# Rescheduled start-up, layer-norm statistics and final output projection in the attention stage of a cross-attention plus MoE kernel

A Trainium2 kernel in raw Bass, reviewed for correctness before it was run.

## The reference

~~~python
import numpy as np
import jax
import jax.numpy as jnp
def _softmax(x, axis=-1):
    return jax.nn.softmax(x, axis=axis)
def _gelu(x):
    return jax.nn.gelu(x, approximate=True)
def _silu(x):
    return jax.nn.silu(x)
def _sigmoid(x):
    return jax.nn.sigmoid(x)
def _layernorm(x, axis=-1, eps=1e-05):
    m = jnp.mean(x, axis=axis, keepdims=True)
    v = jnp.var(x, axis=axis, keepdims=True)
    return (x - m) / jnp.sqrt(v + eps)
def _scatter_add(tgt, idx, src, axis=0):
    return tgt.at[idx].add(src)
def _segment_sum(src, seg, n):
    return jax.ops.segment_sum(src, seg, n)
kernel_name = 'mk_xattn_ffn_d1_seqx_r4_12fd47'
def setup_inputs(seed: int=0):
    np.random.seed(seed)
    _w = jnp.asarray
    def _rec_inputs():
        import jax
        import jax.numpy as jnp
        _rk = jax.random.key(seed)
        x = 7.22e-05 + 1 * jax.random.normal(jax.random.fold_in(_rk, 1), (8, 256, 512), jnp.float32)
        _lenS = 256 - jax.random.randint(jax.random.fold_in(_rk, 7), (8,), 0, max(1, 256 // 4) + 1, jnp.int32)
        _lenS2 = 256 - jax.random.randint(jax.random.fold_in(_rk, 8), (8,), 0, max(1, 256 // 4) + 1, jnp.int32)
        _ctx_2048P = jax.random.normal(jax.random.fold_in(_rk, 11), (8, 16, 512), jnp.float32)
        _ctx_2048c = jax.random.dirichlet(jax.random.fold_in(_rk, 511), 0.3 * jnp.ones((16,), jnp.float32), (8, 256))
        _ctx_2048t = jnp.einsum('bsk,bkd->bsd', _ctx_2048c, _ctx_2048P)
        _ctx_2048t = _ctx_2048t * jax.lax.rsqrt(jnp.mean(jnp.square(_ctx_2048t)) + 1e-12) * 0.953939
        ctx_2048 = 4.13588e-05 + 0.999923 * (_ctx_2048t + 0.3 * jax.random.normal(jax.random.fold_in(_rk, 611), (8, 256, 512), jnp.float32))
        return (x, ctx_2048)
    x, ctx_2048 = _rec_inputs()
    def _L0_xattn_setup():
        import jax, jax.numpy as jnp
        import numpy as np
        N_HEADS = 16
        K_CH = 256 // N_HEADS
        SCALE = 1.0 / np.sqrt(K_CH)
        key = jax.random.key(seed)
        ks = jax.random.split(key, 10)
        B, C, T = (4, 256, 512)
        Cout = 256
        xavier = lambda k, o, i: jax.random.uniform(k, (o, i), jnp.float32, -1.0, 1.0) * np.sqrt(6.0 / (o + i))
        return {'x': jax.random.normal(ks[0], (B, C, T), jnp.float32), 'c': jax.random.normal(ks[1], (B, C, T), jnp.float32), 'Wq': xavier(ks[2], C, C), 'bq': jnp.zeros((C,), jnp.float32), 'Wk': xavier(ks[3], C, C), 'bk': jnp.zeros((C,), jnp.float32), 'Wv': xavier(ks[4], C, C), 'bv': jnp.zeros((C,), jnp.float32), 'Wo': xavier(ks[5], Cout, C), 'bo': jnp.zeros((Cout,), jnp.float32)}
    _L0_xattn_all = _L0_xattn_setup()
    _L0_xattn_in = {k: v for k, v in _L0_xattn_all.items() if k in ('Wq', 'bq', 'Wk', 'bk', 'Wv', 'bv', 'Wo', 'bo')}
    del _L0_xattn_all
    def _L0_ffn_setup():
        import jax, jax.numpy as jnp
        import numpy as np
        B, S, H = (2, 512, 512)
        FFN = 256
        E = 8
        TOP_K = 2
        key = jax.random.key(seed)
        ks = jax.random.split(key, 5)
        scale = 0.02
        hidden_states = jax.random.normal(ks[0], (B, S, H), dtype=jnp.float32)
        Wg = jax.random.normal(ks[1], (E, H), dtype=jnp.float32) * scale
        W1 = jax.random.normal(ks[2], (E, FFN, H), dtype=jnp.float32) * scale
        W3 = jax.random.normal(ks[3], (E, FFN, H), dtype=jnp.float32) * scale
        W2 = jax.random.normal(ks[4], (E, H, FFN), dtype=jnp.float32) * scale
        bias = jnp.zeros((E,), dtype=jnp.float32)
        return {'hidden_states': hidden_states, 'Wg': Wg, 'W1': W1, 'W2': W2, 'W3': W3, 'bias': bias}
    _L0_ffn_all = _L0_ffn_setup()
    _L0_ffn_in = {k: v for k, v in _L0_ffn_all.items() if k in ('Wg', 'W1', 'W2', 'W3', 'bias')}
    del _L0_ffn_all
    return {'x': x, 'ctx_2048': ctx_2048, 'L0_xattn_Wq': _L0_xattn_in['Wq'], 'L0_xattn_bq': _L0_xattn_in['bq'], 'L0_xattn_Wk': _L0_xattn_in['Wk'], 'L0_xattn_bk': _L0_xattn_in['bk'], 'L0_xattn_Wv': _L0_xattn_in['Wv'], 'L0_xattn_bv': _L0_xattn_in['bv'], 'L0_xattn_Wo': _L0_xattn_in['Wo'], 'L0_xattn_bo': _L0_xattn_in['bo'], 'L0_ffn_Wg': _L0_ffn_in['Wg'], 'L0_ffn_W1': _L0_ffn_in['W1'], 'L0_ffn_W2': _L0_ffn_in['W2'], 'L0_ffn_W3': _L0_ffn_in['W3'], 'L0_ffn_bias': _L0_ffn_in['bias']}
def reference(x, ctx_2048, L0_xattn_Wq, L0_xattn_bq, L0_xattn_Wk, L0_xattn_bk, L0_xattn_Wv, L0_xattn_bv, L0_xattn_Wo, L0_xattn_bo, L0_ffn_Wg, L0_ffn_W1, L0_ffn_W2, L0_ffn_W3, L0_ffn_bias):
    import jax
    import jax.numpy as jnp
    def _L0_xattn_ref(x, c, Wq, bq, Wk, bk, Wv, bv, Wo, bo):
        import jax, jax.numpy as jnp
        import numpy as np
        N_HEADS = 16
        K_CH = 256 // N_HEADS
        SCALE = 1.0 / np.sqrt(K_CH)
        B, C, T = x.shape
        H, K = (N_HEADS, K_CH)
        q = jnp.einsum('oc,bct->bot', Wq, x) + bq[None, :, None]
        k = jnp.einsum('oc,bct->bot', Wk, c) + bk[None, :, None]
        v = jnp.einsum('oc,bct->bot', Wv, c) + bv[None, :, None]
        q = q.reshape(B, H, K, T)
        k = k.reshape(B, H, K, -1)
        v = v.reshape(B, H, K, -1)
        scores = jnp.einsum('bhkt,bhks->bhts', q, k) * SCALE
        p = jax.nn.softmax(scores, axis=-1)
        out = jnp.einsum('bhts,bhks->bhkt', p, v)
        out = out.reshape(B, H * K, T)
        return jnp.einsum('oc,bct->bot', Wo, out) + bo[None, :, None]
    def _L0_ffn_ref(hidden_states, Wg, W1, W2, W3, bias):
        import jax, jax.numpy as jnp
        import numpy as np
        B, S, H = (2, 512, 512)
        FFN = 256
        E = 8
        TOP_K = 2
        bsz, seq_len, hidden_dim = hidden_states.shape
        x = hidden_states.reshape(-1, hidden_dim)
        router_logits = x @ Wg.T
        routing_weights = jax.nn.sigmoid(router_logits.astype(jnp.float32))
        scores = routing_weights + bias
        _, top_k_index = jax.lax.top_k(scores, TOP_K)
        top_k_weights = jnp.take_along_axis(routing_weights, top_k_index, axis=1)
        top_k_weights = top_k_weights / top_k_weights.sum(axis=-1, keepdims=True)
        top_k_weights = top_k_weights.astype(x.dtype)
        one_hot = jax.nn.one_hot(top_k_index, Wg.shape[0], dtype=x.dtype)
        expert_w = jnp.einsum('tk,tke->te', top_k_weights, one_hot)
        h1 = jnp.einsum('th,efh->tef', x, W1)
        h3 = jnp.einsum('th,efh->tef', x, W3)
        g = jax.nn.silu(h1) * h3 * expert_w[:, :, None]
        out = jnp.einsum('tef,ehf->th', g, W2)
        return out.reshape(bsz, seq_len, hidden_dim)
    x = x + _L0_xattn_ref(_layernorm(x, axis=-1), ctx_2048, L0_xattn_Wq, L0_xattn_bq, L0_xattn_Wk, L0_xattn_bk, L0_xattn_Wv, L0_xattn_bv, L0_xattn_Wo, L0_xattn_bo)
    x = x + _L0_ffn_ref(_layernorm(x, axis=-1), L0_ffn_Wg, L0_ffn_W1, L0_ffn_W2, L0_ffn_W3, L0_ffn_bias)
    return x
_drawn_inputs = setup_inputs
def setup_inputs(seed=0):
    import zlib
    import numpy as np
    out = dict(_drawn_inputs(seed))
    spreads = {'L0_xattn_bq': (0.0, 0.1),
     'L0_xattn_bk': (0.0, 0.1),
     'L0_xattn_bv': (0.0, 0.1),
     'L0_xattn_bo': (0.0, 0.1),
     'L0_ffn_bias': (0.0, 0.1)}
    factors = {}
    for name, (base, spread) in spreads.items():
        noise = np.random.default_rng([zlib.crc32(name.encode()), seed]).standard_normal(out[name].shape)
        drawn = base * np.exp(spread * noise) if base else spread * noise
        out[name] = jnp.asarray(drawn.astype(out[name].dtype))
    for name, factor in factors.items():
        out[name] = (out[name] * factor).astype(out[name].dtype)
    return out
~~~

## The kernel before

This version passed the check below.

Parts that the change does not touch are left out, as marked.

~~~python
import concourse.bass as bass
from concourse import mybir
from contextlib import ExitStack
F32 = mybir.dt.float32
F32R = mybir.dt.float32r
BF16 = mybir.dt.bfloat16
U32 = mybir.dt.uint32
ALU = mybir.AluOpType
ACT = mybir.ActivationFunctionType
AX = mybir.AxisListType
P = 128
B, C, T = 8, 256, 512
H, HD = 16, 16
CT = C // P
TT = T // P
UNITS, UH = 4, 4
SLOTS = UH * TT
PARTS = 3
QROWS = 6 * HD
KROWS = QROWS + PARTS
VW = 32
K_GROUPS = ((0, 3), (3, 2), (5, 1))
Q_GROUPS = ((0, 0, 3), (3, 1, 2), (5, 2, 1))
STACK_DMAS = len(K_GROUPS) + len(Q_GROUPS)
LAG = UNITS + 1
SCALE = 1.0 / HD ** 0.5
EPS = 1e-5
E, FF = 8, 256
KT = T // P
FT = FF // P
TOKENS = B * C
TILES = TOKENS // P
TOP = 2
WG_COLS = 32
MIN_BLOCKS = 1
BLOCKS = TOP * TOKENS // P + MIN_BLOCKS * E
TABLE = BLOCKS + 1
SHIFT = P.bit_length() - 1
PLANES = 3
CHUNKS = 4
CHUNK = TOP * TILES // CHUNKS
TOP_STEPS = 4
def attention(nc, x, ctx_in, wq, bq, wk, bk, wv, bv, wo, bo, wg, bias, x1, route, top_at, xn_stored, x1_stored,
              q_scratch, o_scratch, r_scratch, xn_rows, out):
    es = ExitStack()
    with es:
        def sb(name, shape, dt):
            return es.enter_context(nc.sbuf_tensor(name, shape, dt))
        def ps(name, shape):
            return es.enter_context(nc.psum_tensor(name, shape, F32))
        def sem(name):
            return es.enter_context(nc.semaphore(name))
# ... lines 53 to 131 left out
        logits_ready, logits_done, exp_neg_done, top_steps = (
            sem(n) for n in ("logits_ready", "logits_done", "exp_neg_done", "top_steps"))
        def x1_at(n, ct):
            v = x1[:, bass.ds(n, 1), ct, :]
            return v.rearrange("p o t -> p (o t)")
        def iterate(engine, step):
            for n in (0, 1):
                for u in range(UNITS):
                    step(n, n % 2, u, n // 2)
            with engine.Fori(1, 3) as i:
                for par in range(2):
                    for u in range(UNITS):
                        step(2 * i + par, par, u, i)
            for n in (6, 7, 8, 9):
                for u in range(UNITS):
                    step(n, n % 2, u, n // 2)
        def qk_bank(m, j):
            return s_ps[j // 2][:, j % 2, :] if isinstance(m, int) and m == 0 else misc[:, :]
        def late(n, first):
            return n >= first if isinstance(n, int) else 2 >= first
        def early(n, last):
            return n <= last if isinstance(n, int) else 5 <= last
        def routes(n, u, ahead=0):
            f = UNITS * (n - B) + u + ahead if isinstance(n, int) else -1
            return f if 0 <= f < B - 1 else None
        def unit_runs(n, u):
            return not isinstance(n, int) or 0 <= UNITS * n + u - LAG < UNITS * B
        block = es.enter_context(nc.Block())
        @block.sync
        def _(sp):
            def load_x(m, par):
                sp.dma_start(x1[:, bass.ds(m, 1), :, :].rearrange("p o c t -> p (o c) t"),
                             x[bass.ds(m, 1)].rearrange("o (c p) t -> p (o c) t", p=P)).then_inc(x_loaded[par], 16)
# ... lines 165 to 193 left out
            def store_o(n, u):
                tc = UNITS * n + u - LAG - 1
                m, mu = (n - 1, u - 2) if u >= 2 else (n - 2, u + 2)
                sp.wait_ge(o_done, tc + 1)
                sp.dma_start(o_scratch[bass.ds(m, 1), mu].rearrange("o r t -> (o r) t"),
# ... lines 199 to 203 left out
                sp.dma_start(den[:, :], den_rows[bass.ds(m, 1), :, HD, :].rearrange("o h t -> (o h) t")
                             ).then_inc(den_loaded, 16)
                for ct in range(CT):
                    src = den_rows[bass.ds(m, 1), 8 * ct:8 * (ct + 1), 0:HD, :]
                    sp.dma_start(o_heads[:, ct, :], src.rearrange("o h r t -> (o h) r t")).then_inc(heads_loaded, 16)
                sp.wait_ge(rden_ready, m + 1)
                sp.dma_start(r_scratch[bass.ds(m, 1)].rearrange("o h (a t) -> (o h a) t", a=8),
                             rden[:, :]).then_inc(rden_stored, 16)
                sp.wait_ge(rden_stored, 16 * (m + 1))
                for ct in range(CT):
                    src = r_scratch[bass.ds(m, 1), 8 * ct:8 * (ct + 1), :].rearrange("o (h r) t -> (o h) r t", r=1)
                    sp.dma_start(r_heads[:, ct, :], src.to_broadcast([8, HD, T])).then_inc(heads_loaded, 16)
            for name, src in (("wq", wq), ("wk", wk), ("wv", wv), ("wo", wo)):
                sp.dma_start(w_sb[name][:, :, :], src.rearrange("(c p) o -> p c o", p=P)).then_inc(w_loaded[name], 16)
                if name == "wq":
                    load_x(0, 0)
                    load_ctx(0, 0)
                    for vec, v in enumerate((bq, bk, bv, bo)):
                        sp.dma_start(vecs[:, vec, :], v.rearrange("p c -> p c")).then_inc(vecs_loaded, 16)
            load_x(1, 1)
            load_ctx(1, 1)
            sp.wait_ge(wg_zero, 1)
            sp.dma_start(wg_sb[:, :, 0:E], wg.rearrange("(k p) e -> p k e", p=P)).then_inc(route_loaded, 16)
            sp.dma_start(bias_row[:, :], bias.to_broadcast([P, E])).then_inc(route_loaded, 16)
            store_parts(0, 0)
            load_stack(0, 0, 0, 0)
            load_stack(0, 0, 0, 1)
            def store_x1(f):
                sp.wait_ge(wo_done, 1 + CT * (f + 1))
                sp.dma_start(out[f].rearrange("(c p) t -> p c t", p=P), x1[:, f, :, :]).then_inc(x1_stored, 16)
            def store_x1n(f):
# ... lines 235 to 268 left out
        def _(pool):
# ... lines 270 to 277 left out
            def norm_scale(m):
                pool.wait_ge(eps_added, m + 1)
                nc.gpsimd.tensor_tensor(rstd[:, :], var_eps[:, :], minus_half[:, :], ALU.pow).then_inc(rstd_ready, 1)
            def split(m):
                pool.wait_ge(part1, m + 1)
                nc.gpsimd.tensor_tensor(qk[:, :, :], qk[:, :, :], parts[:, :, 0, :], ALU.subtract).then_inc(rest1, 1)
                pool.wait_ge(part2, m + 1)
                nc.gpsimd.tensor_tensor(parts[:, :, 2, :], qk[:, :, :], parts[:, :, 1, :],
                                        ALU.subtract).then_inc(part3, 1)
            def normalize(m):
                pool.wait_ge(heads_loaded, 2 * CT * 16 * (m + 1))
                pool.wait_ge(wo_ready, CT * m + 1)
                nc.gpsimd.tensor_tensor(o_norm[:, :, :], o_heads[:, :, :], r_heads[:, :, :],
                                        ALU.mult).then_inc(on_ready, 1)
            norm_scale(0)
            norm_scale(1)
            def x1_scale(f):
                pool.wait_ge(x1_eps_added, f + 1)
                nc.gpsimd.tensor_tensor(rstd_e[:, :], var_eps_e[:, :], minus_half[:, :], ALU.pow
                                        ).then_inc(x1_rstd_ready, 1)
            def step(n, par, u, i):
                if routes(n, u, 1) is not None:
                    x1_scale(routes(n, u, 1))
                if u == 1 and early(n, 6):
                    split(n + 1)
                if u == 2 and late(n, 2):
                    normalize(n - 2)
                if u == 3 and early(n, 5):
                    norm_scale(n + 2)
            iterate(pool, step)
            x1_scale(B - 1)
        @block.scalar
        def _(act):
            def evacuate_qk(m, j):
                act.wait_ge(qk_ready, 4 * m + j + 1)
                if j == 0 and late(m, 1):
                    act.wait_ge(part3, m)
                bias = (bq_sb, bk_sb)[j // CT][:, j % CT:j % CT + 1]
                nc.scalar.activation(qk[:, j // CT, T * (j % CT):T * (j % CT + 1)], qk_bank(m, j), ACT.Identity,
                                     bias=bias).then_inc(qk_done, 1)
            def evacuate_v(m, par, j):
                act.wait_ge(v_ready, 2 * m + j + 1)
                if j == 0 and late(m, 2):
                    act.wait_ge(pv_done, UNITS * TT * (m - 1))
                nc.scalar.copy(v_sb[par][:, 2 * j:2 * j + 2, :, 0:HD],
                               misc[:, :].rearrange("p (s h k) -> p s h k", s=2, h=H)).then_inc(v_done, 1)
            def evacuate_o(tc, n, u):
                act.wait_ge(pv_done, TT * (tc + 1))
                if late(tc, 2):
                    act.wait_ge(o_stored[u % 2], 16 * (2 * n + (u - 6) // 2))
                nc.scalar.copy(o_sb[:, u % 2, :], o_ps[:, :]).then_inc(o_done, 1)
            def route_exp(f):
                act.wait_ge(logits_done, f + 1)
                nc.scalar.activation(exp_neg[:, :, :], logits[:, :, :], ACT.Exp, scale=-1.0).then_inc(exp_neg_done, 1)
            act.wait_ge(vecs_loaded, 4 * 16)
            for j in range(2 * CT):
                evacuate_qk(0, j)
            def step(n, par, u, i):
                tc = UNITS * n + u - LAG
                for pair in range(SLOTS // 2):
                    for slot in (2 * pair, 2 * pair + 1):
                        if unit_runs(n, u):
                            act.wait_ge(st_ready, SLOTS * tc + slot + 1)
                            if slot % UH == 0 and late(tc, 1):
                                act.wait_ge(pv_done, TT * (tc - 1) + slot // UH + 1)
                            nc.scalar.activation(probs[:, slot // UH, slot % UH, :], st_ps[slot % 2][:, :], ACT.Exp,
                                                 scale=SCALE).then_inc(exp_done, 1)
                    if pair == 2 and unit_runs(n, u - 1):
                        evacuate_o(tc - 1, n, u)
                    if early(n, 6) and u == 0 and pair in (2, 4, 6):
                        evacuate_qk(n + 1, pair // 2 - 1)
                    if early(n, 6) and u == 1 and pair == 2:
                        evacuate_qk(n + 1, 3)
                    if early(n, 7) and u == 2 and pair in (2, 5):
                        evacuate_v(n, par, pair // 4)
                    if pair == 1 and routes(n, u, -1) is not None:
                        route_exp(routes(n, u, -1))
            iterate(act, step)
            route_exp(B - 1)
        @block.vector
        def _(dve):
            def norm_stats(m, par, i):
                dve.wait_ge(x_loaded[par], 16 * i + 16)
                for ct in range(CT):
                    nc.vector.bn_stats(stats[:, ct, :], x1_at(m, ct)).then_inc(stats_ready, 1)
                dve.wait_ge(stats_ready, CT * (m + 1))
                nc.vector.memset(pace[:, :], 0.0)
                for ct in range(CT):
                    nc.vector.bn_aggr(mean_var[:, ct, :], stats[:, ct, :]).then_inc(mv_ready, 1)
                dve.wait_ge(mv_ready, CT * (m + 1))
                nc.vector.tensor_scalar(var_eps[:, :], mean_var[:, :, 1], EPS, None, ALU.add).then_inc(eps_added, 1)
            def norm_apply(m):
                dve.wait_ge(rstd_ready, m + 1)
                if late(m, 1):
                    dve.wait_ge(qk_ready, 4 * (m - 1) + CT)
                for ct in range(CT):
                    nc.vector.tensor_scalar(xn[:, ct, :], x1_at(m, ct), mean_var[:, ct, 0:1], rstd[:, ct:ct + 1],
                                            ALU.subtract, ALU.mult).then_inc(xn_ready, 1)
            def round_first(m, par, i):
                dve.wait_ge(qk_done, 4 * (m + 1))
                if late(m, 1):
                    dve.wait_ge(parts_stored[1 - par], 16 * (i + par))
                nc.vector.tensor_copy(parts[:, :, 0, :], qk[:, :, :]).then_inc(part1, 1)
            def round_second(m):
                dve.wait_ge(rest1, m + 1)
                nc.vector.tensor_copy(parts[:, :, 1, :], qk[:, :, :]).then_inc(part2, 1)
            def split_max(m):
                dve.wait_ge(m_ready, m + 1)
                if late(m, 1):
                    dve.wait_ge(m_loaded, 16 * PARTS * m)
                mt = misc[0:H * TT, 0:P]
                nc.vector.tensor_copy(m_parts[:, 0, :], mt).then_inc(m_part1, 1)
                dve.wait_ge(m_part1, m + 1)
                nc.vector.tensor_tensor(m_rest[:, 0, :], mt, m_parts[:, 0, :], ALU.subtract).then_inc(m_rest1, 1)
                dve.wait_ge(m_rest1, m + 1)
                nc.vector.tensor_copy(m_parts[:, 1, :], m_rest[:, 0, :]).then_inc(m_part2, 1)
                dve.wait_ge(m_part2, m + 1)
                nc.vector.tensor_tensor(m_parts[:, 2, :], m_rest[:, 0, :], m_parts[:, 1, :],
                                        ALU.subtract).then_inc(m_done, 1)
            def add_residual(m, ot):
                dve.wait_ge(wo_ready, 1 + CT * m + ot + 1)
                nc.vector.scalar_tensor_tensor(out=x1_at(m, ot), in0=misc[:, :], scalar=bout[:, ot:ot + 1],
                                               in1=x1_at(m, ot), op0=ALU.add, op1=ALU.add).then_inc(wo_done, 1)
            def x1_norm(f):
                dve.wait_ge(wo_done, 1 + CT * (f + 1))
                for ct in range(CT):
                    nc.vector.bn_stats(stats_e[:, ct, :], x1[:, f, ct, :]).then_inc(x1_stats_ready, 1)
                dve.wait_ge(x1_stats_ready, CT * (f + 1))
                for ct in range(CT):
                    nc.vector.bn_aggr(mean_var_e[:, ct, :], stats_e[:, ct, :]).then_inc(x1_mv_ready, 1)
                dve.wait_ge(x1_mv_ready, CT * (f + 1))
                nc.vector.tensor_scalar(var_eps_e[:, :], mean_var_e[:, :, 1], EPS, None, ALU.add
                                        ).then_inc(x1_eps_added, 1)
                dve.wait_ge(x1_rstd_ready, f + 1)
                if f == 0:
                    dve.wait_ge(v_ready, 2 * B)
                    dve.wait_ge(part3, B)
                if f >= 2:
                    dve.wait_ge(xn_stored[f % 2], 16 * (f // 2))
                for ct in range(CT):
                    nc.vector.tensor_scalar(x1n[:, f % 2, ct, :], x1[:, f, ct, :], mean_var_e[:, ct, 0:1],
                                            rstd_e[:, ct:ct + 1], ALU.subtract, ALU.mult).then_inc(x1n_ready, 1)
            def take_x1t(f):
                for ct in range(CT):
# ... lines 422 to 432 left out
            def take_top(f):
                rows = slice(CT * f, CT * (f + 1))
                dve.wait_ge(exp_neg_done, f + 1)
                nc.vector.tensor_scalar(exp_neg_1[:, :, :], exp_neg[:, :, :], 1.0, None, ALU.add
                                        ).then_inc(top_steps, 1)
                dve.wait_ge(top_steps, TOP_STEPS * f + 1)
                nc.vector.reciprocal(route[:, rows, :], exp_neg_1[:, :, :]).then_inc(top_steps, 1)
                dve.wait_ge(top_steps, TOP_STEPS * f + 2)
                nc.vector.tensor_tensor(score[:, :, :], route[:, rows, :],
                                        bias_row[:, :].rearrange("p (o e) -> p o e", o=1).to_broadcast([P, CT, E]),
                                        ALU.add).then_inc(top_steps, 1)
                dve.wait_ge(top_steps, TOP_STEPS * f + 3)
                for ct in range(CT):
                    last = nc.vector.max(top[:, ct, :], score[:, ct, :])
                last.then_inc(top_steps, 1)
                dve.wait_ge(top_steps, TOP_STEPS * (f + 1))
                for ct in range(CT):
                    nc.vector.max_index(top_at[:, CT * f + ct, :], top[:, ct, :], score[:, ct, :])
            def set_ones(buf):
                nc.vector.memset(buf[QROWS:KROWS, :, :], 1.0).then_inc(const_ready, 1)
            dve.wait_ge(vecs_loaded, 4 * 16)
            dve.wait_ge(wo_ready, 1)
            nc.vector.tensor_tensor(bout[:, :], misc[:, 0:CT], bo_sb, ALU.add).then_inc(wo_done, 1)
            norm_stats(0, 0, 0)
            norm_apply(0)
            norm_stats(1, 1, 0)
            set_ones(ks[0])
            norm_apply(1)
            round_first(0, 0, 0)
            dve.wait_ge(part1, 1)
            nc.vector.tensor_tensor(qk[:, :, :], qk[:, :, :], parts[:, :, 0, :], ALU.subtract).then_inc(rest1, 1)
            round_second(0)
            dve.wait_ge(part2, 1)
            nc.vector.tensor_tensor(parts[:, :, 2, :], qk[:, :, :], parts[:, :, 1, :], ALU.subtract).then_inc(part3, 1)
            set_ones(ks[1])
            def step(n, par, u, i):
                f = routes(n, u)
                if f == 0:
                    dve.wait_ge(route_loaded, 32)
                if early(n, 7) and u == 0 and late(n, 2):
                    dve.wait_ge(m_ready, n - 1)
                for slot in range(SLOTS):
                    if early(n, 7) and slot % 2:
                        pair = slot // 2
                        dve.wait_ge(s_ready, (SLOTS // 2) * (UNITS * n + u) + pair + 1)
                        col = SLOTS * u + 2 * pair
                        nc.vector.tensor_reduce(neg_max[par][:, col:col + 2], s_ps[pair % 2][:, :, :], AX.X, ALU.max,
                                                negate=True).then_inc(max_done, 1)
                    if u == 0 and slot == 3 and late(n, 1) and early(n, 8):
                        split_max(n - 1)
                    if u == 1 and early(n, 6):
                        if slot == 7:
                            round_first(n + 1, 1 - par, i + par)
                        if slot == 13:
                            round_second(n + 1)
                    if u == 2 and slot == 0 and late(n, 2):
                        dve.wait_ge(den_loaded, 16 * (n - 1))
                        nc.vector.reciprocal(rden[:, :], den[:, :]).then_inc(rden_ready, 1)
                    if u == 3 and early(n, 5):
                        if slot == 1:
                            norm_stats(n + 2, par, i + 1)
                        if slot == 4:
                            norm_apply(n + 2)
                    if u == 3 and slot in (7, 13) and late(n, 2):
                        add_residual(n - 2, slot // 13)
                    if f is not None:
                        if slot == 6:
                            take_x1t(f)
                        if slot == 10:
                            take_logits_t(f)
                        if slot == 11 and routes(n, u, 1) is not None:
                            x1_norm(f + 1)
                        if slot == 14:
                            take_logits(f)
                    if slot == 4 and routes(n, u, -1) is not None:
                        take_top(routes(n, u, -1))
                if routes(n, u, 1) == 0:
                    x1_norm(0)
            iterate(dve, step)
            for stage in (x1_norm, take_x1t, take_logits_t, take_logits, take_top):
                stage(B - 1)
        @block.tensor
        def _(pe):
            def project_qk(m, par, i, j):
                which, ct_out = j // CT, j % CT
                w, src = (w_sb["wq"], xn) if which == 0 else (w_sb["wk"], ctx_sb[:, par])
                if j == 0:
                    pe.wait_ge(xn_ready, CT * (m + 1))
                    if late(m, 1):
                        pe.wait_ge(qk_done, 4 * m)
# ... lines 523 to 528 left out
                for ct in range(CT):
                    last = nc.tensor.matmul(qk_bank(m, j), w[:, ct, P * ct_out:P * (ct_out + 1)], src[:, ct, :],
                                            start=(ct == 0), stop=(ct == CT - 1))
                last.then_inc(qk_ready, 1)
            def project_v(m, par, j):
                if j == 0:
                    if early(m, 6):
                        pe.wait_ge(qk_done, 4 * (m + 2))
                    else:
                        pe.wait_ge(m_rest1, m)
                else:
                    pe.wait_ge(v_done, 2 * m + 1)
                for half in range(2):
                    s0 = P * (2 * j + half)
                    for ct in range(CT):
                        last = nc.tensor.matmul(misc[:, C * half:C * (half + 1)], ctx_sb[:, par, ct, s0:s0 + P],
                                                w_sb["wv"][:, ct, :], start=(ct == 0), stop=(ct == CT - 1))
                last.then_inc(v_ready, 1)
            def project_out(m, ot):
                if ot == 0:
                    pe.wait_ge(on_ready, m + 1)
                    if early(m, 5):
                        pe.wait_ge(v_done, 2 * (m + 3))
                    else:
                        pe.wait_ge(m_rest1, B)
                pe.wait_ge(wo_done, 1 + CT * m + ot)
                for ct in range(CT):
                    last = nc.tensor.matmul(misc[:, :], w_sb["wo"][:, ct, P * ot:P * (ot + 1)], o_norm[:, ct, :],
                                            start=(ct == 0), stop=(ct == CT - 1))
                last.then_inc(wo_ready, 1)
            def wait_to_transpose(m):
                pe.wait_ge(max_done, UNITS * (SLOTS // 2) * (m + 1))
                pe.wait_ge(v_done, 2 * (m + 1))
                if late(m, 2):
                    pe.wait_ge(wo_done, 1 + CT * (m - 1))
            def transpose_max(par):
                nc.tensor.transpose(misc[0:H * TT, 0:P], neg_max[par][:, :], ident[:, :]).then_inc(m_ready, 1)
            def weigh_values(tc, u, par, st):
                pe.wait_ge(exp_done, SLOTS * tc + UH * (st + 1))
                if st == 0 and late(tc, 1):
                    pe.wait_ge(o_done, tc)
                for j in range(UH):
                    last = nc.tensor.matmul(o_ps[VW * j:VW * (j + 1), :], v_sb[par][:, st, UH * u + j, :],
                                            probs[:, st, j, :], start=(st == 0), stop=(st == TT - 1),
                                            skip_group_check=True)
                last.then_inc(pv_done, 1)
            def turn_x1n(f):
                if f:
                    pe.wait_ge(logits_done, f)
                for ct in range(CT):
                    pe.wait_ge(x1n_ready, CT * f + ct + 1)
                    for kt in range(KT):
                        last = nc.tensor.transpose(s_ps[ct][:, 0, P * kt:P * (kt + 1)],
                                                   x1n[:, f % 2, ct, P * kt:P * (kt + 1)], ident[:, :])
                    last.then_inc(x1t_ready, 1)
            def router_products(f):
                pe.wait_ge(x1t_done, CT * (f + 1))
                for kt in range(KT):
                    last = nc.tensor.matmul(s_ps[0][WG_COLS * kt:WG_COLS * (kt + 1), 0, 0:C], wg_sb[:, kt, :],
                                            x1t[:, kt, :], start=True, stop=True, skip_group_check=True)
                last.then_inc(logits_t_ready, 1)
            def turn_logits(f):
                pe.wait_ge(logits_t_done, f + 1)
                for ct in range(CT):
                    last = nc.tensor.transpose(s_ps[1][:, 0, P * ct:P * (ct + 1)], logits_t[:, P * ct:P * (ct + 1)],
                                               ident[:, :])
                last.then_inc(logits_ready, 1)
            for name in ("wo", "wv"):
                pe.wait_ge(w_loaded[name], 16)
            pe.wait_ge(vecs_loaded, 4 * 16)
            for ot in range(CT):
                for ct in range(CT):
                    last = nc.tensor.matmul(misc[:, ot:ot + 1], w_sb["wo"][:, ct, P * ot:P * (ot + 1)],
                                            bv_sb[:, ct:ct + 1], start=(ct == 0), stop=(ct == CT - 1))
            last.then_inc(wo_ready, 1)
            for name in ("wq", "wk"):
                pe.wait_ge(w_loaded[name], 16)
            pe.wait_ge(ident_ready, 1)
            pe.wait_ge(wo_done, 1)
            for j in range(2 * CT):
                project_qk(0, 0, 0, j)
            def step(n, par, u, i):
                tc = UNITS * n + u - LAG
                cu, cpar = (u - 1, 1 - par) if u else (UNITS - 1, par)
                if early(n, 7):
                    pe.wait_ge(stack_loaded[u], 16 * STACK_DMAS * (n + 1))
                if isinstance(n, int) and n == 1 and u == 1:
                    pe.wait_ge(const_ready, 4)
                if u == 1 and unit_runs(n, u):
                    pe.wait_ge(m_loaded, 16 * PARTS * n)
                    pe.wait_ge(v_done, 2 * n)
                for slot in range(SLOTS):
                    turns = u == 0 and slot == 2 and late(n, 1) and early(n, 8)
                    if turns:
                        wait_to_transpose(n - 1)
                    if early(n, 7):
                        pair, half = slot // 2, slot % 2
                        if half == 0 and (pair >= 2 or u >= 1 or late(n, 1)):
                            pe.wait_ge(max_done, (SLOTS // 2) * (UNITS * n + u) + pair - 1)
                        h, tt = UH * u + slot // TT, slot % TT
                        last = nc.tensor.matmul(s_ps[pair % 2][:, half, :], qs[par][0:QROWS, h, P * tt:P * (tt + 1)],
                                                ks[par][0:QROWS, h, :], start=True, stop=True)
                        if half == 1:
# ... lines 632 to 666 left out
def experts(nc, x1, route, top_at, xn_stored, x1_stored, xn_rows, w1, w3, w2, out):
    es = ExitStack()
    with es:
        def sb(name, shape, dt):
            return es.enter_context(nc.sbuf_tensor(name, shape, dt))
        def ps(name, shape):
            return es.enter_context(nc.psum_tensor(name, shape, F32))
        def sem(name):
            return es.enter_context(nc.semaphore(name))
# ... lines 676 to 789 left out
        def _(pool):
# ... lines 791 to 809 left out
            for chunk in range(CHUNKS):
                js = slice(CHUNK * chunk, CHUNK * (chunk + 1))
                i0 = CHUNK * chunk % TILES
                nc.gpsimd.tensor_tensor(entries[:, js, 0, :], block_hot[:, js, :],
                                        token_1[:, i0:i0 + CHUNK].rearrange("p (i o) -> p i o", o=1).to_broadcast(
                                            [P, CHUNK, BLOCKS]), ALU.mult).then_inc(tokens_entered, 1)
            def gather(b):
                nc.gpsimd.tensor_copy(id_in[:, :], ids[:, bass.ds(b, 1)]).then_inc(id_in_ready, 1)
# ... lines 818 to 824 left out
            def scatter(b):
# ... lines 826 to 830 left out
                nc.gpsimd.indirect_dma_start(out_rows, bass.IndirectOffsetOnAxis(ap=id_out[:, 0:1], axis=0),
                                             y_sb[:, :], None, bounds_check=TOKENS - 1, oob_is_err=False,
                                             compute_op=ALU.add).then_inc(out_written, 16)
            pool.wait_ge(spans_ready, 2)
            pool.wait_ge(table_ready, 1)
# ... lines 836 to 888 left out
        def _(dve):
            def cut_w13(e, par, half):
                kts = slice(KT // 2 * half, KT // 2 * (half + 1))
                dve.wait_ge(w13_hi_cut, 2 * e + half + 1)
                nc.vector.tensor_tensor(w13_lo[par][:, kts, :], w13_raw[par][:, kts, :], f32(w13_hi[par][:, kts, :]),
                                        ALU.subtract).then_inc(w13_cut, 1)
            def cut_w2(e, par):
                dve.wait_ge(w2_hi_cut, e + 1)
                nc.vector.tensor_tensor(w2_lo[par][:, :, :], w2_raw[par][:, :, :], f32(w2_hi[par][:, :, :]),
                                        ALU.subtract).then_inc(w2_cut, 1)
            nc.vector.memset(mask[:, 0:TILES, :], 0.0).then_inc(mask_ready, 1)
            nc.vector.memset(mask[:, 2 * TILES, :], 0.0).then_inc(mask_ready, 1)
# ... lines 901 to 919 left out
            for k in range(TOP):
                nc.vector.tensor_tensor(picked[:, k, :, :], chosen[:, k, :, :], route[:, :, :],
                                        ALU.mult).then_inc(chain, 1)
            count[0] += TOP
            dve.wait_ge(chain, count[0])
# ... lines 925 to 944 left out
            nc.vector.tensor_copy(spans[:, 0:E + 1], start).then_inc(spans_ready, 1)
            nc.vector.tensor_scalar(spans[:, E + 1:E + 2], start[:, E:E + 1], -2.0, None, ALU.add).then_inc(spans_ready, 1)
            link(nc.vector.scalar_tensor_tensor(
                out=place[:, :, :], in0=spread(start[:, 0:E].rearrange("p (o e) -> p o e", o=1), every),
                scalar=float(P), in1=rank_ps[:, 0:TILES, :], op0=ALU.mult, op1=ALU.add))
            for k in range(TOP):
                nc.vector.tensor_tensor(picked[:, k, :, :], chosen[:, k, :, :], place[:, :, :],
                                        ALU.mult).then_inc(chain, 1)
            count[0] += TOP
            dve.wait_ge(chain, count[0])
# ... lines 955 to 966 left out
            for chunk in range(CHUNKS):
                js = slice(CHUNK * chunk, CHUNK * (chunk + 1))
                for plane, part in ((1, f32(weight_hi[:, :, :])), (2, weight_lo[:, :, :])):
                    nc.vector.tensor_tensor(entries[:, js, plane, :], block_hot[:, js, :],
                                            spread(part.rearrange("p k (i o) -> p (k i) o", o=1)[:, js, :],
                                                   [P, CHUNK, BLOCKS]), ALU.mult).then_inc(weights_entered, 1)
                hot = [P, CHUNK, P]
                nc.vector.tensor_tensor(row_hot[:, js, :], spread(lanes[:, :].rearrange("p (o b) -> p o b", o=1), hot),
# ... lines 975 to 979 left out
            nc.vector.scalar_tensor_tensor(out=ids[:, 0:BLOCKS], in0=empty[:, :], scalar=-1.0, in1=table_ps[:, 0, :],
                                           op0=ALU.add, op1=ALU.add).then_inc(table_ready, 1)
            link(nc.vector.tensor_copy(weight_part[:, :], table_ps[:, 2, :]))
            link(nc.vector.tensor_tensor(block_weight[:, 0:BLOCKS], weight_part[:, :], table_ps[:, 1, :], ALU.add))
# ... lines 984 to 987 left out
            def split_rows(b):
                dve.wait_ge(xb_hi_done, b + 1)
                nc.vector.tensor_tensor(xb_lo[:, :, :], t_ps[:, :].rearrange("p (k t) -> p k t", k=KT),
                                        f32(xb_hi[:, :, :]), ALU.subtract).then_inc(xb_done, 1)
            def step(b, e, par, opens, started, has_next):
                dve.wait_ge(silu_done, b + 1)
                nc.vector.scalar_tensor_tensor(out=g[:, :], in0=silu[:, :], scalar=block_weight[:, bass.ds(b, 1)],
                                               in1=h_ps[:, FF:2 * FF], op0=ALU.mult, op1=ALU.mult).then_inc(g_done, 1)
                split_rows(b + 1)
                if opens and has_next:
                    cut_w13(e + 1, 1 - par, 0)
                dve.wait_ge(gt_hi_done, b + 1)
                nc.vector.tensor_tensor(gt_lo[:, :, :], gt_ps[:, :, :], f32(gt_hi[:, :, :]),
                                        ALU.subtract).then_inc(gt_done, 1)
                if opens and has_next:
                    cut_w13(e + 1, 1 - par, 1)
# ... lines 1004 to 1062 left out
def xattn_moe(nc, x, ctx_in, wq, bq, wk, bk, wv, bv, wo, bo, wg, w1, w3, w2, bias, out):
    q_scratch = nc.dram_tensor("q_scratch", [B, 2, PARTS, HD, H, T], BF16, kind="Internal").ap()
    o_scratch = nc.dram_tensor("o_scratch", [B, UNITS, P, T], F32, kind="Internal").ap()
    r_scratch = nc.dram_tensor("r_scratch", [B, H, T], F32, kind="Internal").ap()
    xn_rows = nc.dram_tensor("xn_rows", [B, C, T], F32, kind="Internal").ap()
    with (nc.sbuf_tensor("x1", [P, B, CT, T], F32) as x1, nc.sbuf_tensor("route", [P, TILES, E], F32) as route,
          nc.sbuf_tensor("top_at", [P, TILES, E], U32) as top_at,
          nc.semaphore("xn_stored0") as xn_stored0, nc.semaphore("xn_stored1") as xn_stored1,
          nc.semaphore("x1_stored") as x1_stored):
# ... lines 1072 to 1075 left out
def kernel(x, ctx_2048, L0_xattn_Wq, L0_xattn_bq, L0_xattn_Wk, L0_xattn_bk, L0_xattn_Wv, L0_xattn_bv,
# ... lines 1077 to 1097 left out
    args = [nc.dram_tensor(k, v.shape, mybir.dt.from_np(v.dtype), kind="ExternalInput").ap() for k, v in arrays.items()]
    out = nc.dram_tensor("out", [B, C, T], F32, kind="ExternalOutput").ap()
# ... lines 1100 to 1102 left out
~~~

## The change

The change shortens stalls at both ends of the attention stage and smooths the Vector engine's load in between. At start-up, x is loaded first and the first q/k projections run before the Wo·bv bias product, whose addition moves behind the first q/k split. In the steady loop, layer-norm statistics are split per channel tile and spread over unit 2, so that only the normalisation itself remains in unit 3. For the last batch element the two output projections go to the two `st_ps` banks, so the second no longer waits for the first residual add.

~~~diff
--- before.py
+++ after.py
@@ -144,8 +144,10 @@
                         step(2 * i + par, par, u, i)
             for n in (6, 7, 8, 9):
                 for u in range(UNITS):
                     step(n, n % 2, u, n // 2)
+        def out_bank(m, ot):
+            return st_ps[ot][:, :] if isinstance(m, int) and m == B - 1 else misc[:, :]
         def qk_bank(m, j):
             return s_ps[j // 2][:, j % 2, :] if isinstance(m, int) and m == 0 else misc[:, :]
         def late(n, first):
             return n >= first if isinstance(n, int) else 2 >= first
@@ -212,12 +214,12 @@
                 sp.wait_ge(rden_stored, 16 * (m + 1))
                 for ct in range(CT):
                     src = r_scratch[bass.ds(m, 1), 8 * ct:8 * (ct + 1), :].rearrange("o (h r) t -> (o h) r t", r=1)
                     sp.dma_start(r_heads[:, ct, :], src.to_broadcast([8, HD, T])).then_inc(heads_loaded, 16)
+            load_x(0, 0)
             for name, src in (("wq", wq), ("wk", wk), ("wv", wv), ("wo", wo)):
                 sp.dma_start(w_sb[name][:, :, :], src.rearrange("(c p) o -> p c o", p=P)).then_inc(w_loaded[name], 16)
                 if name == "wq":
-                    load_x(0, 0)
                     load_ctx(0, 0)
                     for vec, v in enumerate((bq, bk, bv, bo)):
                         sp.dma_start(vecs[:, vec, :], v.rearrange("p c -> p c")).then_inc(vecs_loaded, 16)
             load_x(1, 1)
@@ -301,9 +303,9 @@
                 if u == 1 and early(n, 6):
                     split(n + 1)
                 if u == 2 and late(n, 2):
                     normalize(n - 2)
-                if u == 3 and early(n, 5):
+                if u == 2 and early(n, 5):
                     norm_scale(n + 2)
             iterate(pool, step)
             x1_scale(B - 1)
         @block.scalar
@@ -355,25 +357,25 @@
             iterate(act, step)
             route_exp(B - 1)
         @block.vector
         def _(dve):
-            def norm_stats(m, par, i):
+            def norm_stats(m, par, i, ct):
                 dve.wait_ge(x_loaded[par], 16 * i + 16)
-                for ct in range(CT):
-                    nc.vector.bn_stats(stats[:, ct, :], x1_at(m, ct)).then_inc(stats_ready, 1)
+                nc.vector.bn_stats(stats[:, ct, :], x1_at(m, ct)).then_inc(stats_ready, 1)
+            def norm_sums(m):
                 dve.wait_ge(stats_ready, CT * (m + 1))
                 nc.vector.memset(pace[:, :], 0.0)
                 for ct in range(CT):
                     nc.vector.bn_aggr(mean_var[:, ct, :], stats[:, ct, :]).then_inc(mv_ready, 1)
                 dve.wait_ge(mv_ready, CT * (m + 1))
                 nc.vector.tensor_scalar(var_eps[:, :], mean_var[:, :, 1], EPS, None, ALU.add).then_inc(eps_added, 1)
-            def norm_apply(m):
-                dve.wait_ge(rstd_ready, m + 1)
-                if late(m, 1):
-                    dve.wait_ge(qk_ready, 4 * (m - 1) + CT)
-                for ct in range(CT):
-                    nc.vector.tensor_scalar(xn[:, ct, :], x1_at(m, ct), mean_var[:, ct, 0:1], rstd[:, ct:ct + 1],
-                                            ALU.subtract, ALU.mult).then_inc(xn_ready, 1)
+            def norm_apply(m, ct):
+                if ct == 0:
+                    dve.wait_ge(rstd_ready, m + 1)
+                    if late(m, 1):
+                        dve.wait_ge(qk_ready, 4 * (m - 1) + CT)
+                nc.vector.tensor_scalar(xn[:, ct, :], x1_at(m, ct), mean_var[:, ct, 0:1], rstd[:, ct:ct + 1],
+                                        ALU.subtract, ALU.mult).then_inc(xn_ready, 1)
             def round_first(m, par, i):
                 dve.wait_ge(qk_done, 4 * (m + 1))
                 if late(m, 1):
                     dve.wait_ge(parts_stored[1 - par], 16 * (i + par))
@@ -395,13 +397,13 @@
                 nc.vector.tensor_tensor(m_parts[:, 2, :], m_rest[:, 0, :], m_parts[:, 1, :],
                                         ALU.subtract).then_inc(m_done, 1)
             def add_residual(m, ot):
                 dve.wait_ge(wo_ready, 1 + CT * m + ot + 1)
-                nc.vector.scalar_tensor_tensor(out=x1_at(m, ot), in0=misc[:, :], scalar=bout[:, ot:ot + 1],
+                nc.vector.scalar_tensor_tensor(out=x1_at(m, ot), in0=out_bank(m, ot), scalar=bout[:, ot:ot + 1],
                                                in1=x1_at(m, ot), op0=ALU.add, op1=ALU.add).then_inc(wo_done, 1)
             def x1_norm(f):
-                dve.wait_ge(wo_done, 1 + CT * (f + 1))
-                for ct in range(CT):
+                for ct in range(CT):
+                    dve.wait_ge(wo_done, 1 + CT * f + ct + 1)
                     nc.vector.bn_stats(stats_e[:, ct, :], x1[:, f, ct, :]).then_inc(x1_stats_ready, 1)
                 dve.wait_ge(x1_stats_ready, CT * (f + 1))
                 for ct in range(CT):
                     nc.vector.bn_aggr(mean_var_e[:, ct, :], stats_e[:, ct, :]).then_inc(x1_mv_ready, 1)
@@ -449,22 +451,27 @@
                 for ct in range(CT):
                     nc.vector.max_index(top_at[:, CT * f + ct, :], top[:, ct, :], score[:, ct, :])
             def set_ones(buf):
                 nc.vector.memset(buf[QROWS:KROWS, :, :], 1.0).then_inc(const_ready, 1)
-            dve.wait_ge(vecs_loaded, 4 * 16)
-            dve.wait_ge(wo_ready, 1)
-            nc.vector.tensor_tensor(bout[:, :], misc[:, 0:CT], bo_sb, ALU.add).then_inc(wo_done, 1)
-            norm_stats(0, 0, 0)
-            norm_apply(0)
-            norm_stats(1, 1, 0)
+            for m in (0, 1):
+                for ct in range(CT):
+                    norm_stats(m, m, 0, ct)
+                norm_sums(m)
+                if m == 0:
+                    for ct in range(CT):
+                        norm_apply(0, ct)
             set_ones(ks[0])
-            norm_apply(1)
+            for ct in range(CT):
+                norm_apply(1, ct)
             round_first(0, 0, 0)
             dve.wait_ge(part1, 1)
             nc.vector.tensor_tensor(qk[:, :, :], qk[:, :, :], parts[:, :, 0, :], ALU.subtract).then_inc(rest1, 1)
             round_second(0)
             dve.wait_ge(part2, 1)
             nc.vector.tensor_tensor(parts[:, :, 2, :], qk[:, :, :], parts[:, :, 1, :], ALU.subtract).then_inc(part3, 1)
+            dve.wait_ge(vecs_loaded, 4 * 16)
+            dve.wait_ge(wo_ready, 1)
+            nc.vector.tensor_tensor(bout[:, :], misc[:, 0:CT], bo_sb, ALU.add).then_inc(wo_done, 1)
             set_ones(ks[1])
             def step(n, par, u, i):
                 f = routes(n, u)
                 if f == 0:
@@ -484,16 +491,18 @@
                         if slot == 7:
                             round_first(n + 1, 1 - par, i + par)
                         if slot == 13:
                             round_second(n + 1)
-                    if u == 2 and slot == 0 and late(n, 2):
+                    if u == 2 and slot == (2 if early(n, 7) else 0) and late(n, 2):
                         dve.wait_ge(den_loaded, 16 * (n - 1))
                         nc.vector.reciprocal(rden[:, :], den[:, :]).then_inc(rden_ready, 1)
-                    if u == 3 and early(n, 5):
-                        if slot == 1:
-                            norm_stats(n + 2, par, i + 1)
-                        if slot == 4:
-                            norm_apply(n + 2)
+                    if u == 2 and early(n, 5):
+                        if slot in (7, 11):
+                            norm_stats(n + 2, par, i + 1, slot // 11)
+                        if slot == 13:
+                            norm_sums(n + 2)
+                    if u == 3 and early(n, 5) and slot in (3, 5):
+                        norm_apply(n + 2, slot // 5)
                     if u == 3 and slot in (7, 13) and late(n, 2):
                         add_residual(n - 2, slot // 13)
                     if f is not None:
                         if slot == 6:
@@ -550,11 +559,12 @@
                     if early(m, 5):
                         pe.wait_ge(v_done, 2 * (m + 3))
                     else:
                         pe.wait_ge(m_rest1, B)
-                pe.wait_ge(wo_done, 1 + CT * m + ot)
-                for ct in range(CT):
-                    last = nc.tensor.matmul(misc[:, :], w_sb["wo"][:, ct, P * ot:P * (ot + 1)], o_norm[:, ct, :],
+                if ot == 0 or not (isinstance(m, int) and m == B - 1):
+                    pe.wait_ge(wo_done, 1 + CT * m + ot)
+                for ct in range(CT):
+                    last = nc.tensor.matmul(out_bank(m, ot), w_sb["wo"][:, ct, P * ot:P * (ot + 1)], o_norm[:, ct, :],
                                             start=(ct == 0), stop=(ct == CT - 1))
                 last.then_inc(wo_ready, 1)
             def wait_to_transpose(m):
                 pe.wait_ge(max_done, UNITS * (SLOTS // 2) * (m + 1))
@@ -592,22 +602,22 @@
                 for ct in range(CT):
                     last = nc.tensor.transpose(s_ps[1][:, 0, P * ct:P * (ct + 1)], logits_t[:, P * ct:P * (ct + 1)],
                                                ident[:, :])
                 last.then_inc(logits_ready, 1)
+            for name in ("wq", "wk"):
+                pe.wait_ge(w_loaded[name], 16)
+            for j in range(2 * CT):
+                project_qk(0, 0, 0, j)
             for name in ("wo", "wv"):
                 pe.wait_ge(w_loaded[name], 16)
             pe.wait_ge(vecs_loaded, 4 * 16)
             for ot in range(CT):
                 for ct in range(CT):
                     last = nc.tensor.matmul(misc[:, ot:ot + 1], w_sb["wo"][:, ct, P * ot:P * (ot + 1)],
                                             bv_sb[:, ct:ct + 1], start=(ct == 0), stop=(ct == CT - 1))
             last.then_inc(wo_ready, 1)
-            for name in ("wq", "wk"):
-                pe.wait_ge(w_loaded[name], 16)
             pe.wait_ge(ident_ready, 1)
             pe.wait_ge(wo_done, 1)
-            for j in range(2 * CT):
-                project_qk(0, 0, 0, j)
             def step(n, par, u, i):
                 tc = UNITS * n + u - LAG
                 cu, cpar = (u - 1, 1 - par) if u else (UNITS - 1, par)
                 if early(n, 7):
~~~

## The check

The check is the build for the chip, then a run in the instruction-level simulator with its race detector on. The run must end, and the outputs must be finite and agree with the reference within bounds. The ways it can end:

A. it passes
B. a data race: two accesses to the same memory (SBUF, PSUM or DRAM) that nothing orders, a PSUM bank conflict among them
C. a semaphore race: a wait that different increments can meet, or an increment or clear that is not ordered with a wait and can change what the wait sees
D. deadlock or hang: instructions wait on each other for ever, whether the build finds the cycle, the simulator stops, or the run times out
E. NaN or inf turns up in an output or on the way
F. wrong values: finite, but they differ from the reference by more than the check allows
G. a read of memory that was never written or still holds another tile's data, or an access out of bounds
H. the build refuses the kernel: no space, an operand or instruction that the hardware rules do not allow, or a check of the builder such as low-precision accumulation
I. the chip stops the program with an error

## The review, before the run

**Last projection in `st_ps`.** `out_bank` selects `st_ps[ot]` only for the Python integer m = 7, that is n = 9, u = 3, on both PE and DVE.
- Score tiles end at tc = 4·9 + 0 − 5 = 31, in step (9, 0).
- PE passes `pe.wait_ge(exp_done, SLOTS * tc + UH * (st + 1))` for tc = 31, st = 3, which is 512 and covers every exp. It does so before the pv result that feeds `on_ready` 8. ACT has therefore finished with both banks.
- The router stages shown use `s_ps`, not `st_ps`.
- A `[P, 512]` fp32 output fills one bank. PE writing `st_ps[1]` while DVE reads `st_ps[0]` touches separate tensors.
- DVE waits for `wo_ready` 16 and 17, and PE makes 1 + 16 = 17 increments. Dropping the `wo_done` 16 wait is right, because the second product no longer overwrites the first bank.

**PE preamble.** `project_qk(0)` writes `s_ps` through `qk_bank`, and nothing writes those banks earlier. It needs wq and wk (waited), `xn_ready` 2, and ctx, whose wait must sit inside the function because the old preamble had none outside. The bias product then writes `misc`. PE still executes `pe.wait_ge(wo_done, 1)` before any step can put `project_qk(1)` there.

**Cycle check at start.**
- DVE reaches `bout` after part3. That needs `qk_done` 4 from ACT, which needs `qk_ready` 4 from PE.
- PE supplies `qk_ready` before it waits for `wo_done`.
- `norm_apply(1)` needs `qk_ready` 2, also before that wait.
- SP issues the weights wq, wk, wv and wo and `load_x(1, 1)` before its `wg_zero` wait.
- No cycle. `bout` is first read after a `wo_ready` increment that follows `wo_done` 1.

**Norm buffers.** Each m still gives two `stats_ready`, two `mv_ready`, one `eps_added` and two `xn_ready`.
- `norm_sums(n+2)` overwrites `mean_var` at (n, 2, slot 13). The previous readers, `norm_apply(n+1)`, ran at (n−1, 3) or in the preamble.
- Pool overwrites `rstd` only after `eps_added` n+3, which DVE issues after those readers.
- `var_eps` is rewritten after `rstd_ready` for the previous m has been awaited.
- `stats` is rewritten after the earlier `mv_ready` wait.
- `slot // 11` gives 0 and 1 for slots 7 and 11. `slot // 5` gives 0 and 1 for slots 3 and 5.
- `xn` is protected by the `qk_ready` wait at ct = 0, and ct = 1 follows on the same queue.

**Pool order.** At u = 2 Pool runs `normalize(n-2)` and then `norm_scale(n+2)`. The first needs the reciprocal at DVE slot 2 (slot 0 for n ≥ 8). The second needs slot 13. DVE consumes `rstd_ready` only at (n, 3, slot 3). It already depended on `normalize` before the change, because `norm_scale` came later on the same queue. Both sides use `early(n, 5)`, so m = 2..7 match.

**Least trusted place.** `dve.wait_ge(x_loaded[par], 16 * i + 16)` moves from (n, 3, slot 1) to (n, 2, slot 7), and the SP step that issues `load_x(n+2)` is not shown.
- With DVE held at slot 7, pairs 0..3 of unit 2 are reduced. The `max_done` wait lets PE issue pairs 4 and 5, so PE stops at slot 12.
- ACT can then reach pair 5. That satisfies an SP wait on `o_done` for unit 2, and on `rden_ready`, which is set at slot 2. A wait on `v_ready` is met if `project_v(n, 1)` is issued by slot 11, as ACT's pair-5 evacuation suggests.
- Only a load placed behind an SP wait for work beyond these points, in the rest of unit 2 or later, would close a cycle. `x1` has a private slice per m, so the load needs no free buffer and can be issued early.
- Waiting earlier does not let two loads satisfy one `x_loaded` count.

**Per-tile wait in `x1_norm`.** `1 + CT * f + ct + 1` is the add of that tile, and at f = 7 the values are 16 and 17. Both are reached.

**Numerics, shapes, space.** The arithmetic is the same on the same operands, with no new buffers. `bo_sb` is read after `vecs_loaded`, and ACT keeps its own wait for bq and bk. The extra symbolic waits and slices are forms the loop already used.

Chances: A 0.85, B 0.04, C 0.01, D 0.06, E 0.005, F 0.015, G 0.005, H 0.01, I 0.005.

Forecast: A

## The result

The version passed the check.

## Which parts matter

Each of these was run through the same check:

- the change without its part at lines 554 to 609 (from `pe.wait_ge(wo_done, 1 + CT * m + ot)`) of the kernel before: deadlocked ("DeadlockException: Deadlock detected! / simulate(): machine quiescent with 21 timeline(s) still parked — deadlock: /   core 0 I-2319: parked on SemWait { wait: SyncWait { sync_type: semaphore, id: 120, ant_name: Some("qk_ready"), wait_mode: sem_ge_imm, wait_value: Some(2), wait_reg: None }, receive_overhead_ns: 7 }")

## Why

The start-up order is the part that a run decides. The Vector engine now computes `bout`, the only preamble increment of `wo_done`, after its first split. In code order it first passes `dve.wait_ge(qk_ready, 4 * (m - 1) + CT)` in `norm_apply(1, 0)`, which for m = 1 is `qk_ready` 2. The change therefore also moves the `project_qk(0, 0, 0, j)` loop on the Tensor engine ahead of the bias product and ahead of `pe.wait_ge(wo_done, 1)`. Four `qk_ready` increments are issued before that wait, so the Vector engine does not wait on something behind the Tensor engine's wait.

The run without the part at lines 554 to 609 shows what happens otherwise. There the Tensor engine keeps its old order: bias product, `pe.wait_ge(wo_done, 1)`, and only then `project_qk`. The new Vector order has the `qk_ready` wait first and the `wo_done` increment later. The Vector engine waits for the Tensor engine's projections, and the Tensor engine waits for the Vector engine's `bout`. The tool reports a wait on `qk_ready` with `wait_value: Some(2)`, which is this wait's value. The message does not name the engine.

Moving the bias product later is safe for its bank. `qk_bank` sends batch element 0 to `s_ps`, so `misc` is not shared with those projections. The kept `pe.wait_ge(wo_done, 1)` stops later projections from overwriting `misc` before the addition that makes `bout` has read it.

The last output projection uses `st_ps[ot]` on both sides through one function, `out_bank`.
- The last scores unit is tc = 4·9 + 0 − 5 = 31.
- The last of its values (st = 3) are weighed after `exp_done` reaches 16·31 + 4·4 = 512, so by then every exponential has finished reading `st_ps`.
- `on_ready` 8 follows from those values through `o_done`, the loads and `normalize(7)`, so the product cannot start earlier.

The two tiles then lie in separate banks. That is why the second product may skip `wo_done` 16 while the first residual add still reads. Dropping that wait with both tiles left in `misc` would let the Tensor engine write a bank that the Vector engine is reading (not run). Changing `out_bank` on one engine only would make the add read another tensor (not run on its own). The run above also lost the Tensor side of this change, but it deadlocked at start-up and never tested it.

The counts survive the split of the norm stages. Each batch element still gives two `stats_ready`, two `mv_ready`, one `eps_added` and two `xn_ready`.
- `slot // 11` and `slot // 5` both select tiles 0 and 1.
- `norm_sums(n + 2)` runs in unit 2, after `norm_apply(n + 1)`, which runs in unit 3 of step n − 1 or in the preamble. `mean_var` and `rstd` have been read before they are replaced.
- A `norm_sums` placed ahead of that apply would have mixed two elements' statistics (not run).
- `x1_norm` now waits for `1 + CT * f + ct + 1`, exactly the add that writes the tile it reads.

The passing run shows that the earlier `x_loaded` wait in unit 2 was met in the simulator, although the step that issues `load_x(n + 2)` is not printed. No run separates the `st_ps` change, the norm split, the earlier load of x or the move of `norm_scale` to unit 2, so their necessity or independence is not run. Nothing shows how much time the change saves.

## On a chip

The pass leaves open whether the new schedule is faster on a chip and by how much; nothing shown measures it. The Trainium skill's PSUM page says that two engines on the same bank and quadrant at once raise an error; here the code's semaphores and the split into `st_ps[0]` and `st_ps[1]` keep them apart, but no chip run is shown.

## The review in hindsight

The forecast was right, and the deciding step was the start-up cycle check: "PE supplies `qk_ready` before it waits for `wo_done`", together with "`norm_apply(1)` needs `qk_ready` 2, also before that wait." The run without the Tensor part stalled on `qk_ready` 2, the value that the review had worked out.

The count for the last projection was also sound. It took the bound 512 for `exp_done` and the total of 17 for `wo_ready`, and showed that `st_ps` is idle before the product writes it.

The review gave its least trust to the moved `x_loaded` wait rather than to the start-up order. That was a fair choice, because the loading step is left out while the start-up order could mostly be worked out from printed lines. In the passing run that wait was met.

## What to carry to other kernels

When work that increments a semaphore moves later on one engine, list every wait that it now stands behind, and check that each engine meeting those waits does not itself, directly or through another engine, wait for the moved increment first. Two reorderings on different engines can be safe only as a pair: here the Vector half without the Tensor part deadlocked. When a wait is dropped because the output moved to another PSUM bank, check that writer and reader both moved, and that the bank's earlier readers have finished.
